# A change to a kernel

A Trainium2 kernel in raw Bass. Each change is traced through the code before it is run; then its result is given, and at the end why.

## The inputs

From the reference program:

~~~python
kernel_name = 'mk_recurrent_d2_jaxref_r4_c12e85'
~~~

The reference program's inputs, by name, type and shape:

~~~text
L0_attn_x: float32 [8, 512, 256]
L0_attn_Wq: float32 [256, 256]
L0_attn_Wk: float32 [256, 256]
L0_attn_Wv: float32 [256, 256]
L0_attn_norm_w: float32 [8, 32]
L0_attn_Wo: float32 [256, 256]
L0_attn_bo: float32 [256]
L0_attn_diff_weight: float32 []
L0_ffn_w_route: float32 [8, 256]
L0_ffn_compress: float32 [16, 256]
L0_ffn_routed: float32 [8, 256, 16]
L1_attn_W_in: float32 [3072, 256]
L1_attn_b_in: float32 [3072]
L1_attn_k_dist_emb: float32 [11, 64]
L1_attn_v_dist_emb: float32 [11, 64]
L1_attn_W_out: float32 [256, 1024]
L1_attn_b_out: float32 [256]
L1_ffn_theta: float32 [256, 256]
L1_ffn_phi: float32 [256, 256]
L1_ffn_theta_noise: float32 [256, 256]
L1_ffn_phi_noise: float32 [256, 256]
~~~

## The kernel

This version passes the check below. Parts that the changes do not touch are left out, as marked.

~~~python
from contextlib import ExitStack
import numpy as np
import concourse.bass as bass
from concourse import mybir
F32 = mybir.dt.float32
F32R = mybir.dt.float32r
I32 = mybir.dt.int32
ALU = mybir.AluOpType
ACT = mybir.ActivationFunctionType
X = mybir.AxisListType.X
P = 128
B, S, E = 8, 512, 256
KC = E // P
QT = S // P
LN_EPS = 1e-5
H0 = 8
DH0 = E // H0
F0 = DH0 // 2
HG = 4
HALF = 4
UNITS = 16
NE, R = 8, 16
# ... lines 23 to 34 stand in the diff
H1 = 16
D1 = 64
HP = H1 // 2
NREL = 8
# ... lines 39 to 41 left out
TT = TOK // P
BLK = 32
# ... lines 44 to 47 left out
def wait(eng, sem, value):
    if not (isinstance(value, int) and value <= 0):
        eng.wait_ge(sem, value)
def stand_alone(eng, passed):
    eng.sem_inc(passed, 1)
def over_batches(eng, body, before=1):
    for b in range(before):
        body(b)
# ... lines 56 to 73 stand in the diff
    jobs = []
    for slot, (kind, shift, k) in zip(SLOTS, JOBS):
        by_half = kind in ("PROJ", "M")
# ... lines 77 to 80 left out
FIRST_JOBS = [("XT", 0, 0), ("XT", 0, 1), ("PROJ", 0, 0), ("PROJ", 1, 0), ("V", 0, 0), ("V", 0, 1),
              ("PROJ", 2, 0), ("M", 0, 0)]
# ... lines 83 to 90 left out
        def sb(name, shape, dt=F32):
            return ctx.enter_context(nc.sbuf_tensor(name, shape, dt))
# ... lines 93 to 106 left out
        self.probs, self.sums, self.at, self.xb, self.xn = rooms(
            (4, HG, S), (2, HG, S), (HALF, S), (QT, E), (QT, E))
        self.work, self.ot, self.q2, self.th, self.wout, self.sq, self.kt = rooms(
            (KC * 3 * H1 * D1,), (HP, TOK), (TT, E), (TT, E), (HP, E), (2, 2 * E), (2, TOK))
# ... lines 111 to 117 left out
        self.ident = sb("ident", [P, P])
# ... lines 119 to 158 left out
def layer0(nc, io, io1, shared, x1_dram):
    with ExitStack() as ctx:
        def sb(name, shape, dt=F32):
            return ctx.enter_context(nc.sbuf_tensor(name, shape, dt))
        def bank(name):
            return ctx.enter_context(nc.psum_tensor(name, [P, 512], F32))
        def sem(name):
            return ctx.enter_context(nc.semaphore(name))
        ident = shared.ident
# ... lines 168 to 174 left out
        one_dw, neg_dw = sb("one_dw", [P, 1]), sb("neg_dw", [P, 1])
        rank8 = sb("rank8", [P, NE])
        pick = sb("pick", [P, HALF, BLK])
        mhalf = sb("mhalf", [P, QT])
# ... lines 179 to 184 stand in the diff
        qst = [sb(f"qst{i}", [P, HG, S], F32R) for i in range(HALF)]
        kst = [sb(f"kst{i}", [P, HG, S], F32R) for i in range(HALF)]
# ... lines 187 to 210 stand in the diff
        a_bank = bank("a_bank0")
        d_bank = bank("d_bank")
        misc = bank("misc0")
        first_banks = (a_bank, d_bank, misc, t_bank[0], t_bank[1])
# ... lines 215 to 220 left out
        m.x_load = sem("x_load0")
# ... lines 222 to 228 stand in the diff
        m.xt_low = sem("xt_low0")
# ... lines 230 to 236 left out
        m.vnew_ok = sem("vnew_ok0")
        m.v_ok = sem("v_ok0")
        m.lc_ok = sem("lc_ok0")
        m.s_done = sem("s_done0")
        m.max_done = sem("max_done0")
# ... lines 242 to 248 stand in the diff
        m.sum_ok = sem("sum_ok0")
        m.a_done = sem("a_done0")
        m.d_done = sem("d_done0")
        m.a_evac = sem("a_evac0")
# ... lines 253 to 259 stand in the diff
        m.ss_ok = sem("ss_ok0")
        m.ms_ok = sem("ms_ok0")
        m.rms_ok = sem("rms_ok0")
        m.ot_psum = sem("ot_psum0")
        m.ot_evac = sem("ot_evac0")
        m.prod_ok = sem("prod_ok0")
# ... lines 266 to 272 stand in the diff
        m.gate_e = sem("gate_e0")
        m.z_ok = sem("z_ok0")
        m.zt_psum = sem("zt_psum0")
# ... lines 276 to 282 left out
        m.x1_ok = sem("x1_ok0")
# ... lines 284 to 289 left out
        def x1_tile(b, t):
# ... lines 291 to 300 stand in the diff
            sp.dma_start(xb[:, :, :], io["x"][0].rearrange("(t p) c -> p t c", p=P)).then_inc(m.x_load, 16)
            for dst, src in (
                    (ident[:, :], io["ident"]), (wqk, io["wqk"].rearrange("(k p) h n -> p k h n", p=P)),
                    (wcat[:, :, :], io["wcat"].rearrange("(k p) n -> p k n", p=P)),
# ... lines 305 to 312 stand in the diff
                stand_alone(sp, m.sp_passed)
# ... lines 314 to 317 left out
            def fill_stacks(i, slot):
                sp.wait_ge(m.parked, 32 * i + 32)
                for r in range(4):
                    for side, stack, part in ((0, qst, r // 2), (1, kst, r % 2)):
# ... lines 322 to 331 stand in the diff
                sp.dma_start(xb[:, :, :], io["x"][b].rearrange("(t p) c -> p t c", p=P)).then_inc(m.x_load, 16)
# ... lines 333 to 336 left out
            def store_x1(b, t):
                sp.wait_ge(m.x1_ok, QT * b + t + 1)
                stand_alone(sp, m.sp_passed)
                sp.dma_start(x1_dram[t * P:(t + 1) * P, b, :], x1_tile(b, t)).then_inc(m.x1_stored[t % 2], 16)
# ... lines 341 to 345 left out
            def body(b):
                for hf, v_, kind, i, k in slots(b):
# ... lines 348 to 352 left out
                    if kind == "PROJ":
                        park_parts(i)
# ... lines 355 to 364 stand in the diff
                    if kind == "PROJ":
# ... lines 366 to 369 left out
                return out
# ... lines 371 to 377 stand in the diff
            shared.load_last(sp, io1)
# ... lines 379 to 383 left out
        def _(pe):
            pe.wait_ge(m.w_load, 16 * LOADS)
            def job(kind, i, k, bank):
# ... lines 387 to 399 left out
                if kind == "V":
                    if k == 0:
                        pe.wait_ge(m.xt_sum, i + 1)
                    for kc in range(KC):
                        mm = pe.matmul(bank[:, 0:WCAT], xt[:, kc, k * P:(k + 1) * P], wcat[:, kc, :],
# ... lines 405 to 416 stand in the diff
                        mm = pe.transpose(bank[:, t * P:(t + 1) * P], dt_[:, t * P:(t + 1) * P], ident[:, :])
                    mm.then_inc(m.td_psum, 1)
                if kind == "TA":
                    pe.wait_ge(m.a_evac, HALF * (i + 1))
                    for hf in range(HALF):
# ... lines 422 to 428 stand in the diff
                if kind == "ZT":
                    pe.wait_ge(m.z_ok, i + 1)
# ... lines 431 to 440 left out
            def score_max(n, w, slot, i):
# ... lines 442 to 445 left out
                pe.matmul(s_bank[S_BANK[w]][:, :], qst[slot][0:MROW, j, c * P:(c + 1) * P], kst[slot][0:MROW, j, :],
# ... lines 447 to 453 stand in the diff
                          qst[slot][0:MROW + MROWS, j, :], start=True, stop=True).then_inc(m.t_done, 1)
            def value_step(b, hf, c):
# ... lines 456 to 462 left out
                for h in range(HG):
                    mm = pe.matmul(a_bank[BLK * h:BLK * h + BLK, :],
# ... lines 465 to 478 stand in the diff
                nonlocal prev
                wait(pe, *drained(*prev))
                job(kind, i, k, misc)
                prev = (kind, i, 0 if kind in ("PROJ", "M") else k)
# ... lines 483 to 485 left out
            def first_job(n):
# ... lines 487 to 492 left out
                job(kind, i, i if kind == "PROJ" else k, first_banks[n % len(first_banks)])
            for n in range(len(FIRST_JOBS) - 2):
# ... lines 495 to 501 stand in the diff
                if n == UNITS + 2:
# ... lines 503 to 510 stand in the diff
                nonlocal prev
                last = isinstance(b, int) and b >= B - 1
# ... lines 513 to 516 left out
                for hf in range(HALF):
                    for w in range(UNITS):
# ... lines 519 to 523 left out
                        if w % 4 == 3:
                            step = 4 * hf + w // 4 - LAG
                            if step >= 0:
# ... lines 527 to 544 stand in the diff
            for n, (kind, i, k) in enumerate(LAST_JOBS):
# ... lines 546 to 552 left out
        def _(act):
            act.wait_ge(m.w_load, 16 * LOADS)
            act.activation(wqk_h[:, :, :, :], wqk, ACT.Copy).then_inc(m.wsplit, 1)
            def exp_tile(b, hf, w):
                g = HALF * UNITS * b + UNITS * hf + w
                act.wait_ge(m.t_done, g + 1)
# ... lines 559 to 568 stand in the diff
                    act.wait_ge(m.xt_psum, KC * i + k + 1)
                    if k == 0:
                        wait(act, m.proj_psum, 4 * i)
                        wait(act, m.xt_sum, i)
                    act.activation(xt_h[:, k, :], bank[:, :], ACT.Copy).then_inc(m.xt_high, 1)
                if kind == "PROJ":
                    act.wait_ge(m.proj_psum, i + 1)
                    wait(act, m.parked, 32 * i)
# ... lines 577 to 594 stand in the diff
                    act.activation(th[:, k, :], o[:, k, :], ACT.Square, accum_out=ss[:, k:k + 1]).then_inc(m.ss_ok, 1)
                if kind == "OT":
                    act.wait_ge(m.ot_psum, KC * i + k + 1)
                    wait(act, m.wf_psum, QT * i)
                    act.activation(ot[:, k, :], bank[:, :], ACT.Copy).then_inc(m.ot_evac, 1)
                if kind == "ZT":
                    act.wait_ge(m.zt_psum, i + 1)
                    act.activation(zt[:, :], bank[:, :], ACT.Copy).then_inc(m.zt_evac, 1)
                if kind == "WF":
                    act.wait_ge(m.wf_psum, QT * i + k + 1)
                    if k == 0:
                        act.wait_ge(m.ss_ok, QT * (i + 1))
                    act.activation(th[:, k, :], bank[:, E:2 * E], ACT.Tanh).then_inc(m.tanh_ok, 1)
# ... lines 608 to 620 stand in the diff
                for hf in range(HALF):
# ... lines 622 to 652 stand in the diff
            def norm_stats(b, tiles):
# ... lines 654 to 656 left out
            def norm_ends(b):
                dve.wait_ge(m.stats, QT * (b + 1))
                wait(dve, m.veps_ok, b)
# ... lines 660 to 682 stand in the diff
            for kc in range(KC):
                dve.tensor_scalar(wo[:, kc, :], wo[:, kc, :], normw[:, kc:kc + 1], one_dw[:, 0:1], ALU.mult,
                                  ALU.mult).then_inc(m.fold, 1)
            dve.tensor_scalar(bo[:, :], bo[:, :], one_dw[:, 0:1], None, ALU.mult).then_inc(m.fold, 1)
# ... lines 687 to 693 stand in the diff
                    dve.wait_ge(m.xt_high, KC * i + k + 1)
                    dve.tensor_tensor(xt_l[:, k, :], bank[:, :], xt_h[:, k, :].bitcast(F32),
                                      ALU.subtract).then_inc(m.xt_low, 1)
                if kind == "PROJ":
# ... lines 698 to 739 stand in the diff
                    wait(dve, m.x1_ok, QT * (i - 1) + k + 1)
                    dve.scalar_tensor_tensor(s_[:, k, :], bank[:, 0:E], rms[:, k:k + 1], bo[:, :],
# ... lines 742 to 748 stand in the diff
                lg = lc[:, :, 0:NE]
                w8 = rank8[:, :].unsqueeze(1).to_broadcast([P, QT, NE])
# ... lines 751 to 771 left out
            def gate_end(b):
# ... lines 773 to 779 left out
                dve.tensor_tensor(gt[:, 4, :, :], gt[:, 1, :, :], wide(7), ALU.mult).then_inc(m.gate, 1)
                dve.wait_ge(m.gate, n + 4)
# ... lines 782 to 794 stand in the diff
                if kind == "PROJ" and i < 2:
                    zero_rows(i)
# ... lines 797 to 804 stand in the diff
                jobs = layer0_jobs(b)
                for hf in range(HALF):
                    for w in range(UNITS):
# ... lines 808 to 831 stand in the diff
            over_batches(dve, body, 2)
# ... lines 833 to 838 left out
        def _(pool):
            def rstd_of(b):
# ... lines 841 to 862 stand in the diff
                pool.tensor_tensor(xt[:, :, :], xt_h[:, :, :].bitcast(F32), xt_l[:, :, :].bitcast(F32),
                                   ALU.add).then_inc(m.xt_sum, 1)
            def rms_of(b):
                pool.wait_ge(m.ss_ok, QT * (b + 1))
                wait(pool, m.wf_gate, QT * b)
                stand_alone(pool, m.pool_passed)
                pool.tensor_scalar(ms[:, :], ss[:, :], 1.0 / E, EPS32, ALU.mult, ALU.add).then_inc(m.ms_ok, 1)
                pool.wait_ge(m.ms_ok, b + 1)
                pool.tensor_tensor(rms[:, :], ms[:, :], mhalf[:, :], ALU.pow).then_inc(m.rms_ok, 1)
            def residual(b, k):
                pool.wait_ge(m.wf_gate, QT * b + k + 1)
                pool.tensor_tensor(g_[:, k, :], s_[:, k, :], g_[:, k, :], ALU.mult).then_inc(m.prod_ok, 1)
                pool.wait_ge(m.prod_ok, QT * b + k + 1)
                if k == 0:
                    pool.wait_ge(m.xr_load, 16 * (b + 1))
                if not (isinstance(b, int) and b >= B - 1):
                    wait(pool, m.x1_stored[k % 2], 16 * (QT // 2 * b + k // 2))
                pool.tensor_tensor(x1_tile(b, k), xr[:, k, :], g_[:, k, :], ALU.add).then_inc(m.x1_ok, 1)
# ... lines 881 to 916 stand in the diff
def layer1_steps():
    steps = [("V", k) for k in range(2 * TT)] + [("Q", 0), ("K", 0)]
# ... lines 919 to 931 left out
        def sb(name, shape, dt=F32):
            return ctx.enter_context(nc.sbuf_tensor(name, shape, dt))
        def banks(name, n=1):
            return ctx.enter_context(nc.psum_tensor(name, [P, n, 512], F32))
        def sem(name):
            return ctx.enter_context(nc.semaphore(name))
# ... lines 938 to 945 left out
        ident, apart, own, kdx = shared.ident, shared.apart, shared.own, shared.kdx
# ... lines 947 to 950 left out
        xb, xn, xr = sb("xb1", [P, TT, E]), sb("xn1", [P, TT, E]), sb("xr1", [P, TT, E])
        stat, mv = sb("stat1", [P, TT, 6]), sb("mv1", [P, TT, 2])
        veps, rstd = sb("veps1", [P, TT]), sb("rstd1", [P, TT])
# ... lines 954 to 965 left out
        sq, q2, th = shared.sq, shared.q2, shared.th
# ... lines 967 to 994 left out
        m.rstd_ok = sem("rstd_ok1")
        m.xn_ok = sem("xn_ok1")
        m.xt_psum = sem("xt_psum1")
# ... lines 998 to 1005 left out
        m.v_ok = sem("v_ok1")
# ... lines 1007 to 1306 left out
            def normalise(i):
                dve.wait_ge(m.rstd_ok, i + 1)
                wait(dve, m.xt_psum, KC * i)
                for t in range(TT):
                    ins = dve.tensor_scalar(xn[:, t, :], xb[:, t, :], mv[:, t, 0:1], rstd[:, t:t + 1],
                                            ALU.subtract, ALU.mult)
                ins.then_inc(m.xn_ok, 1)
# ... lines 1314 to 1520 left out
def layout1(a):
# ... lines 1522 to 1544 left out
    return {k: np.ascontiguousarray(v) for k, v in out.items()}
def layout0(a):
# ... lines 1547 to 1556 stand in the diff
        "wcat": np.concatenate([a["L0_attn_Wv"].T, a["L0_ffn_w_route"].T, a["L0_ffn_compress"].T], axis=1),
# ... lines 1558 to 1560 left out
        "dw": a["L0_attn_diff_weight"].reshape(1),
        "routed": a["L0_ffn_routed"].transpose(0, 2, 1).reshape(NE * R, E),
# ... lines 1563 to 1569 stand in the diff
    x1 = nc.dram_tensor("x1", [S, B, E], F32).ap()
# ... lines 1571 to 1579 left out
    arrays, io = {}, []
# ... lines 1581 to 1589 left out
~~~

## The check

Each version is built for the chip and then run in the instruction-level simulator with its race detector on. The run must end, and the outputs must be finite and agree with the reference within bounds. A version can fail by a data race, a semaphore race, a deadlock, NaN or inf, wrong values, a read of memory that it has not written, or a refusal by the build. The simulator fills memory that was never written with NaN and refuses most reads of bytes that still belong to an earlier tile. The race detector takes semaphore waits and drains, with what follows from them, as order. Queue order serves between TensorE's matmuls and transposes, except in the row-tile case below; on another engine it does not order a compute instruction's write after an earlier compute instruction's read, whatever the distance. It also counts as data races, when nothing orders them, two engines on one PSUM bank and 32-partition quadrant, reads included; two matmuls from different row tiles of one tiling mode into one bank and quadrant; and two Pool instructions in which different Q7 cores both read or both write the same 16 partitions, the cores being counted from each operand's start partition. A wait on an engine's compute instruction covers its earlier compute instructions. Most reads of SBUF or PSUM bytes last written under another tensor's name are refused, padding included.

## Change 1, to the kernel above

~~~diff
--- before.py
+++ after.py
@@ -23,12 +23,12 @@
 WCAT = E + NE + R
 STACK = 4 * F0
 MROW = 96
-MROWS = 2 * HG
-LEAD = 24
+MROWS = 2
+LEAD = 28
 S_BANK = [w % 3 for w in range(UNITS - 1)] + [1]
 S_BACK = [next(d for d in range(1, UNITS) if S_BANK[w - d] == S_BANK[w]) for w in range(UNITS)]
-D_PARTS = ((0, 0), (1, 1), (2, 0), (3, 1), (3, 0))
-SUMS = 11
+PAIRS = 2
+SUMS = PAIRS * HALF
 LAG = 2
 SCALE0 = float(F0) ** -0.5
 EPS32 = float(np.finfo(np.float32).eps)
@@ -56,18 +56,20 @@
     with eng.Fori(before, B - 1) as b:
         body(b)
     body(B - 1)
-SLOTS = ((0, 1), (0, 4), (0, 6), (0, 9), (0, 11), (0, 14),
-         (1, 0), (1, 1), (1, 4), (1, 5), (1, 7), (1, 9), (1, 10), (1, 13),
-         (2, 0), (2, 3), (2, 5), (2, 8), (2, 10), (2, 11), (2, 14),
-         (3, 1), (3, 5), (3, 7), (3, 9), (3, 13))
-JOBS = (("PROJ", 3, 0), ("V", 0, 2), ("V", 0, 3), ("M", 1, 0), ("XT", 1, 0), ("XT", 1, 1), ("TD", -1, 0),
-        ("TA", -1, 0), ("TA", -1, 1), ("TA", -1, 2), ("TA", -1, 3), ("M", 2, 0), ("PROJ", 4, 0), ("V", 1, 0),
-        ("PROJ", 5, 0), ("OT", -1, 0), ("OT", -1, 1), ("ZT", -1, 0), ("M", 3, 0), ("WF", -1, 0), ("WF", -1, 1),
-        ("PROJ", 6, 0), ("WF", -1, 2), ("WF", -1, 3), ("M", 4, 0), ("V", 1, 1))
-STATS, NORMS = ((0, 2), (0, 3)), ((0, 6), (0, 9))
-NORM_ENDS, VALUES_COPY = (0, 3), (0, 7)
-GATE, GATE_END, GATED = (1, 15), (3, 6), (3, 15)
-SUM_STEP, LATE_SUMS, EVAC_STEP = 9, (2, 8), 7
+SLOTS = ((0, 1), (0, 2), (0, 5), (0, 6), (0, 12), (0, 14), (0, 15),
+         (1, 0), (1, 1), (1, 2), (1, 4), (1, 5), (1, 6), (1, 13),
+         (2, 0), (2, 4), (2, 5), (2, 6), (2, 8), (2, 10), (2, 13),
+         (3, 1), (3, 4), (3, 6), (3, 8), (3, 13))
+JOBS = (("PROJ", 3, 0), ("V", 0, 2), ("V", 0, 3), ("M", 1, 1), ("XT", 1, 0), ("XT", 1, 1), ("TD", -1, 0),
+        ("PROJ", 4, 0), ("TA", -1, 0), ("TA", -1, 1), ("TA", -1, 2), ("TA", -1, 3), ("M", 2, 0), ("V", 1, 0),
+        ("PROJ", 5, 0), ("OT", -1, 0), ("OT", -1, 1), ("M", 3, 1), ("ZT", -1, 0), ("WF", -1, 0), ("WF", -1, 1),
+        ("PROJ", 6, 0), ("WF", -1, 2), ("M", 4, 0), ("WF", -1, 3), ("V", 1, 1))
+assert len(SLOTS) == len(JOBS) and tuple(sorted(SLOTS)) == SLOTS
+STATS, NORMS = ((0, 2), (0, 3)), ((0, 9), (0, 10))
+NORM_ENDS, VALUES_COPY = (0, 3), (0, 8)
+GATE, GATE_EXP, GATE_END = (0, 14), (1, 2), (2, 15)
+SQUARES = ((2, 0), (2, 1), (2, 2), (2, 3))
+SUM_STEPS, EVAC_STEP, DEVAC = (3, 11), 7, (0, 13)
 def layer0_jobs(b):
     nxt = not (isinstance(b, int) and b >= B - 1)
     prv = not (isinstance(b, int) and b < 1)
@@ -179,6 +181,7 @@
         xb, xn = shared.xb, shared.xn
         stat, mv = sb("stat", [P, QT, 6]), sb("mv", [P, QT, 2])
         veps, rstd = sb("veps", [P, QT]), sb("rstd", [P, QT])
+        negm, nmr = sb("negm", [P, QT]), sb("nmr", [P, QT])
         xt = sb("xt", [P, KC, S])
         xt_h, xt_l = sb("xt_h", [P, KC, S], F32R), sb("xt_l", [P, KC, S], F32R)
         qk_h, qk_l = sb("qk_h", [P, S], F32R), sb("qk_l", [P, S], F32R)
@@ -187,24 +190,24 @@
         vnew = sb("vnew", [P, QT, WCAT])
         v = sb("v", [P, QT, E])
         lc = sb("lc", [P, QT, NE + R])
-        negmax = sb("negmax", [P, 2, QT, HG])
-        msplit = sb("msplit", [P, QT, 2, HG], F32R)
-        mrow = sb("mrow", [P, S], F32R)
+        negmax = sb("negmax", [P, 2, HG, QT])
+        mh, ml = sb("mh", [HG * QT, P], F32R), sb("ml", [HG * QT, P], F32R)
         probs = shared.probs
-        which = probs[:, 0, :, :]
         sums = shared.sums
         wqk = sums[:, 0, 0:2, :].rearrange("p a (k n) -> p a k n", k=HALF)
         at = shared.at
         dt_ = sb("dt", [P, S])
         rec = sb("rec", [P, QT, HALF, HG])
-        an = sb("an", [P, HALF, HG, DH0])
         o = sb("o", [P, QT, E])
         ss, ms, rms = sb("ss", [P, QT]), sb("ms", [P, QT]), sb("rms", [P, QT])
         ot = sb("ot", [P, KC, S])
         gt = sb("gt", [P, 8, QT, NE])
         gs = sb("gs", [P, 8, QT])
         z, zt = sb("z", [P, QT, NE, R]), sb("zt", [P, S])
-        th, s_, g_ = sb("th", [P, QT, E]), sb("s_", [P, QT, E]), sb("g_", [P, QT, E])
+        th, sg = sb("th", [P, QT, E]), sb("sg", [P, 2, QT, E])
+        s_, g_ = sg[:, 0, :, :], sg[:, 1, :, :]
+        an = sg[:, :, :, :].rearrange("p a b (s h e) -> p (a b s) h e", s=2, h=HG).rearrange(
+            "p (t s) h e -> p t s h e", t=QT)
         xr, x1o = sb("xr", [P, QT, E]), sb("x1o", [P, 2, E])
         s_bank = [bank("s_bank0"), bank("s_bank1"), bank("s_bank2")]
         t_bank = [bank("t_bank0"), bank("t_bank1")]
@@ -222,7 +225,9 @@
         m.stats = sem("stats0")
         m.aggr = sem("aggr0")
         m.veps_ok = sem("veps_ok0")
+        m.negm_ok = sem("negm_ok0")
         m.rstd_ok = sem("rstd_ok0")
+        m.nmr_ok = sem("nmr_ok0")
         m.xn_ok = sem("xn_ok0")
         m.xt_psum = sem("xt_psum0")
         m.xt_high = sem("xt_high0")
@@ -242,7 +247,6 @@
         m.m_high = sem("m_high0")
         m.m_low = sem("m_low0")
         m.m_psum = sem("m_psum0")
-        m.m_evac = sem("m_evac0")
         m.m_placed = sem("m_placed0")
         m.t_done = sem("t_done0")
         m.exp_done = sem("exp_done0")
@@ -253,7 +257,6 @@
         m.d_evac = sem("d_evac0")
         m.td_psum = sem("td_psum0")
         m.recip_ok = sem("recip_ok0")
-        m.rec_ok = sem("rec_ok0")
         m.ta_psum = sem("ta_psum0")
         m.an_ok = sem("an_ok0")
         m.o_ok = sem("o_ok0")
@@ -266,7 +269,6 @@
         m.zeros = sem("zeros0")
         m.zeros_late = sem("zeros_late0")
         m.mhalf_ok = sem("mhalf_ok0")
-        m.which_ok = sem("which_ok0")
         m.fold = sem("fold0")
         m.gate = sem("gate0")
         m.gate_d = sem("gate_d0")
@@ -291,10 +293,11 @@
             return o[:, t, :] if isinstance(b, int) and b >= B - 1 else x1o[:, t % 2, :]
         def drained(kind, i, k):
             return {"XT": (m.xt_low, KC * i + k + 1), "PROJ": (m.qk_low, i + 1), "V": (m.vnew_ok, QT * i + k + 1),
-                    "M": (m.m_evac, i + 1), "TD": (m.recip_ok, i + 1), "TA": (m.an_ok, QT * i + k + 1),
+                    "M": (m.m_low, i + 1), "TD": (m.recip_ok, i + 1), "TA": (m.an_ok, QT * i + k + 1),
                     "OT": (m.ot_evac, KC * i + k + 1), "ZT": (m.zt_evac, i + 1),
                     "WF": (m.wf_gate, QT * i + k + 1)}[kind]
-        LOADS = 11
+        LOADS = 10
+        GATES = 17
         block = ctx.enter_context(nc.Block())
         @block.sync
         def _(sp):
@@ -305,8 +308,7 @@
                     (wo[:, :, :], io["wo"].rearrange("(k p) n -> p k n", p=P)),
                     (normw[:, :], io["normw"]), (routed[:, :], io["routed"]),
                     (bo[:, :], io["bo"].partition_broadcast(P)), (dw[:, :], io["dw"].partition_broadcast(P)),
-                    (rank8[:, :], io["rank8"].partition_broadcast(P)), (pick[:, :, :], io["pick"]),
-                    (which[MROW:MROW + MROWS], io["which"])):
+                    (rank8[:, :], io["rank8"].partition_broadcast(P)), (pick[:, :, :], io["pick"])):
                 sp.dma_start(dst, src).then_inc(m.w_load, 16)
             def park_parts(i):
                 sp.wait_ge(m.qk_high, i + 1)
@@ -322,10 +324,11 @@
                         src = park[part, 64 * side:64 * side + 64, :].rearrange("(h f) q -> f h q", f=F0)
                         sp.dma_start(stack[slot][F0 * r:F0 * r + F0, :, :].bitcast(F32), src).then_inc(m.stacked, 16)
             def place_max(i, slot):
-                sp.wait_ge(m.m_evac, i + 1)
-                sp.dma_start(qst[slot][MROW:MROW + MROWS, :, :].bitcast(F32),
-                             mrow[MROW:MROW + MROWS, :].bitcast(F32).unsqueeze(1).to_broadcast([MROWS, HG, S])
-                             ).then_inc(m.m_placed, 16)
+                rows = [qst[slot][MROW + a:MROW + a + 1, :, :].rearrange("p h q -> p (h q)").bitcast(F32) for a in range(MROWS)]
+                sp.wait_ge(m.m_high, i + 1)
+                sp.dma_start(rows[0], mh[:, :].bitcast(F32)).then_inc(m.m_placed, 16)
+                sp.wait_ge(m.m_low, i + 1)
+                sp.dma_start(rows[1], ml[:, :].bitcast(F32)).then_inc(m.m_placed, 16)
             def load_x(b):
                 wait(sp, m.xn_ok, QT * b)
                 stand_alone(sp, m.sp_passed)
@@ -355,10 +358,15 @@
                         fill_stacks(i, k)
                     if kind == "M":
                         place_max(i, k)
-                    if kind == "WF" and k < QT - 1:
-                        store_x1(i, k)
+                        if hf == 2 and not (isinstance(b, int) and b < 1):
+                            store_x1(b - 1, 0)
+                    if kind == "PROJ" and hf == 3 and not (isinstance(b, int) and b < 1):
+                        store_x1(b - 1, 1)
+                if isinstance(b, int) and b >= B - 1:
+                    store_x1(b - 1, 1)
                 if not (isinstance(b, int) and b < 1):
-                    store_x1(b - 1, QT - 1)
+                    store_x1(b - 1, 2)
+                    store_x1(b - 1, 3)
             def slots(b):
                 out = [(0, -1, "START", 0, 0)]
                 for (hf, v_), kind, i, k in layer0_jobs(b):
@@ -371,7 +379,7 @@
             over_batches(sp, body, 2)
             load_residual(B - 1)
             sp.wait_ge(m.a_done, 16 * B)
-            sp.wait_ge(m.d_done, len(D_PARTS) * B)
+            sp.wait_ge(m.d_done, SUMS * B)
             sp.wait_ge(m.xt_psum, KC * B)
             shared.load_first(sp, io1)
             sp.wait_ge(m.ta_psum, QT * B)
@@ -405,12 +413,9 @@
                                        start=(kc == 0), stop=(kc == KC - 1))
                     mm.then_inc(m.v_psum, 1)
                 if kind == "M":
-                    pe.wait_ge(m.m_low, i + 1)
-                    for c in range(QT):
-                        mm = pe.matmul(bank[MROW:MROW + MROWS, c * P:(c + 1) * P],
-                                       msplit[:, c, :, :].bitcast(F32).rearrange("p a h -> p (a h)"),
-                                       ident[:, :], start=True, stop=True)
-                    mm.then_inc(m.m_psum, 1)
+                    pe.wait_ge(m.max_done, UNITS * (i + 1))
+                    pe.transpose(bank[0:HG * QT, 0:P], negmax[:, k, :, :].rearrange("p h c -> p (h c)"),
+                                 ident[:, :]).then_inc(m.m_psum, 1)
                 if kind == "TD":
                     pe.wait_ge(m.d_evac, i + 1)
                     for t in range(QT):
@@ -422,7 +427,7 @@
                         mm = pe.transpose(bank[:, hf * P:(hf + 1) * P], at[:, hf, k * P:(k + 1) * P], ident[:, :])
                     mm.then_inc(m.ta_psum, 1)
                 if kind == "OT":
-                    pe.wait_ge(m.o_ok, QT * (i + 1))
+                    pe.wait_ge(m.o_ok, i + 1)
                     for t in range(QT):
                         mm = pe.transpose(bank[:, t * P:(t + 1) * P], o[:, t, k * P:(k + 1) * P], ident[:, :])
                     mm.then_inc(m.ot_psum, 1)
@@ -447,7 +452,7 @@
                           start=True, stop=True).then_inc(m.s_done, 1)
             def score_exp(g, w, slot, i):
                 if w == 0:
-                    pe.wait_ge(m.m_placed, 16 * (i + 1))
+                    pe.wait_ge(m.m_placed, 16 * MROWS * (i + 1))
                 wait(pe, m.exp_done, g - 1)
                 c, j = w // 4, w % 4
                 pe.matmul(t_bank[w % 2][:, :], kst[slot][0:MROW + MROWS, j, c * P:(c + 1) * P],
@@ -465,14 +470,13 @@
                                    v[:, c, hg * P + h * DH0:hg * P + (h + 1) * DH0], probs[:, c, h, :],
                                    start=(c == 0), stop=(c == 3))
                 mm.then_inc(m.a_done, 1)
-            def denominators(b, d):
-                hf, buf = D_PARTS[d]
-                if d == 0:
+            def denominators(b, hf, pair):
+                if hf == 0 and pair == 0:
                     wait(pe, m.d_evac, b)
-                pe.wait_ge(m.sum_ok, SUMS * b + (3, 6, 9, 10, 11)[d])
+                pe.wait_ge(m.sum_ok, SUMS * b + PAIRS * hf + pair + 1)
                 for h in range(HG):
-                    mm = pe.matmul(d_bank[BLK * h:BLK * h + BLK, :], pick[:, hf, :], sums[:, buf, h, :],
-                                   start=(d == 0), stop=(d == len(D_PARTS) - 1))
+                    mm = pe.matmul(d_bank[BLK * h:BLK * h + BLK, :], pick[:, hf, :], sums[:, pair, h, :],
+                                   start=(hf == 0 and pair == 0), stop=(hf == HALF - 1 and pair == PAIRS - 1))
                 mm.then_inc(m.d_done, 1)
             prev = None
             def side(kind, i, k):
@@ -495,7 +499,7 @@
                 first_job(n)
             for n in range(LEAD):
                 if n % UNITS == 0:
-                    pe.wait_ge(m.zeros, 2 * (n // UNITS) + 2)
+                    pe.wait_ge(m.zeros, 3 * (n // UNITS) + 3)
                 score_max(n, n % UNITS, n // UNITS, n // UNITS)
                 if n == UNITS - 1:
                     first_job(len(FIRST_JOBS) - 2)
@@ -503,8 +507,7 @@
                     first_job(len(FIRST_JOBS) - 1)
             for n in range(len(FIRST_JOBS) - len(first_banks), len(FIRST_JOBS) - 1):
                 pe.wait_ge(*done(n))
-            pe.wait_ge(m.zeros_late, HALF)
-            pe.wait_ge(m.which_ok, HALF)
+            pe.wait_ge(m.zeros_late, 6)
             pe.wait_ge(m.fold, 5)
             prev = FIRST_JOBS[-1]
             def body(b):
@@ -527,18 +530,20 @@
                                 value_step(b, step // 4, step % 4)
                             elif not (isinstance(b, int) and b < 1):
                                 value_step(b - 1, (step + 16) // 4, (step + 16) % 4)
-                        if w == SUM_STEP and hf:
-                            denominators(b, hf - 1)
-                        if hf == 0 and w in LATE_SUMS and not (isinstance(b, int) and b < 1):
-                            denominators(b - 1, 3 + LATE_SUMS.index(w))
+                        if w in SUM_STEPS:
+                            pair = SUM_STEPS.index(w)
+                            if hf:
+                                denominators(b, hf - 1, pair)
+                            elif not (isinstance(b, int) and b < 1):
+                                denominators(b - 1, HALF - 1, pair)
                         for (jh, jw), kind, i, k in jobs:
                             if (jh, jw) == (hf, w):
                                 side(kind, i, (3, 0, 1, 2)[hf] if kind == "PROJ" else k)
             over_batches(pe, body, 2)
             for step in range(16 - LAG, 16):
                 value_step(B - 1, step // 4, step % 4)
-            denominators(B - 1, 3)
-            denominators(B - 1, 4)
+            for pair in range(PAIRS):
+                denominators(B - 1, HALF - 1, pair)
             wait(pe, *drained(*prev))
             pe.wait_ge(m.max_done, B * HALF * UNITS)
             pe.wait_ge(m.exp_done, B * HALF * UNITS)
@@ -559,10 +564,7 @@
                 c, j = w // 4, w % 4
                 if j == 0:
                     wait(act, m.a_done, 4 * (HALF * b + hf - 1) + c + 1)
-                    if hf:
-                        wait(act, m.sum_ok, SUMS * b + 3 * (hf - 1) + max(c, 1))
-                    else:
-                        wait(act, m.sum_ok, SUMS * (b - 1) + 10 + c // 2)
+                    wait(act, m.sum_ok, SUMS * b + PAIRS * (hf - 1) + c // 2 + 1)
                 act.activation(probs[:, c, j, :], t_bank[w % 2][:, :], ACT.Exp, scale=SCALE0).then_inc(m.exp_done, 1)
             def side(kind, i, k, bank=misc):
                 if kind == "XT":
@@ -577,18 +579,23 @@
                     act.activation(qk_h[:, :], bank[:, :], ACT.Copy).then_inc(m.qk_high, 1)
                 if kind == "V":
                     act.wait_ge(m.v_psum, QT * i + k + 1)
-                    wait(act, m.lc_ok, i)
                     act.activation(vnew[:, k, :], bank[:, 0:WCAT], ACT.Copy).then_inc(m.vnew_ok, 1)
                 if kind == "M":
                     act.wait_ge(m.m_psum, i + 1)
-                    wait(act, m.m_placed, 16 * i)
-                    act.activation(mrow[MROW:MROW + MROWS, :], bank[MROW:MROW + MROWS, :], ACT.Copy).then_inc(m.m_evac, 1)
+                    wait(act, m.m_placed, 16 * MROWS * i)
+                    act.activation(mh[:, :], bank[0:HG * QT, 0:P], ACT.Copy).then_inc(m.m_high, 1)
+                if kind == "VCOPY":
+                    wait(act, m.a_done, 16 * i)
+                    wait(act, m.z_ok, i)
+                    act.wait_ge(m.vnew_ok, QT * (i + 1))
+                    act.activation(lc[:, :, :], vnew[:, :, E:WCAT], ACT.Copy).then_inc(m.lc_ok, 1)
+                    act.activation(v[:, :, :], vnew[:, :, 0:E], ACT.Copy).then_inc(m.v_ok, 1)
                 if kind == "DEV":
-                    act.wait_ge(m.d_done, len(D_PARTS) * (i + 1))
+                    act.wait_ge(m.d_done, SUMS * (i + 1))
                     wait(act, m.td_psum, i)
                     act.activation(dt_[:, :], d_bank[:, :], ACT.Copy).then_inc(m.d_evac, 1)
                 if kind == "SQ":
-                    act.wait_ge(m.o_ok, QT * i + k + 1)
+                    act.wait_ge(m.o_ok, i + 1)
                     if k == 0:
                         wait(act, m.ms_ok, i)
                         wait(act, m.wf_gate, QT * i)
@@ -608,13 +615,22 @@
                 if kind == "GEXP":
                     act.wait_ge(m.gate_d, i + 1)
                     act.activation(gs[:, 5, :], gs[:, 4, :], ACT.Exp).then_inc(m.gate_e, 1)
+            def normalise(b, tiles):
+                act.wait_ge(m.nmr_ok, b + 1)
+                wait(act, m.xt_psum, KC * b)
+                for t in tiles:
+                    act.activation(xn[:, t, :], xb[:, t, :], ACT.Identity, scale=rstd[:, t:t + 1],
+                                   bias=nmr[:, t:t + 1]).then_inc(m.xn_ok, 1)
+            def values_out(y, hf):
+                act.wait_ge(m.a_done, 4 * (y + 1))
+                if hf % 2:
+                    act.activation(at[:, hf, :], a_bank[:, :], ACT.Copy, scale=neg_dw[:, 0:1]).then_inc(m.a_evac, 1)
+                else:
+                    act.activation(at[:, hf, :], a_bank[:, :], ACT.Copy).then_inc(m.a_evac, 1)
+            normalise(0, range(QT))
             for n, (kind, i, k) in enumerate(FIRST_JOBS):
                 side(kind, i, k, first_banks[n % len(first_banks)])
-                if (kind, k) == ("V", 1):
-                    for slot in range(HALF):
-                        act.activation(kst[slot][MROW:MROW + MROWS, :, :], which[MROW:MROW + MROWS],
-                                       ACT.Copy).then_inc(m.which_ok, 1)
-                    act.wait_ge(m.which_ok, HALF)
+            act.wait_ge(m.fold, 5)
             def body(b):
                 first = isinstance(b, int) and b < 1
                 jobs = layer0_jobs(b)
@@ -622,31 +638,33 @@
                     for w in range(UNITS):
                         exp_tile(b, hf, w)
                         if w == EVAC_STEP:
-                            if hf:
-                                act.wait_ge(m.a_done, 4 * (HALF * b + hf))
-                                if hf == 1:
-                                    wait(act, m.ta_psum, QT * b)
-                                act.activation(at[:, hf - 1, :], a_bank[:, :], ACT.Copy).then_inc(m.a_evac, 1)
-                            elif not first:
-                                act.wait_ge(m.a_done, 16 * b)
-                                act.activation(at[:, 3, :], a_bank[:, :], ACT.Copy).then_inc(m.a_evac, 1)
-                        if (hf, w) == (0, 9) and not first:
+                            if hf == 1:
+                                wait(act, m.ta_psum, QT * b)
+                            if hf or not first:
+                                values_out(HALF * b + hf - 1, (hf - 1) % HALF)
+                        if (hf, w) == VALUES_COPY:
+                            side("VCOPY", b, 0)
+                        if not (isinstance(b, int) and b >= B - 1):
+                            for n in range(2):
+                                if (hf, w) == NORMS[n]:
+                                    normalise(b + 1, (2 * n, 2 * n + 1))
+                        if (hf, w) == DEVAC and not first:
                             side("DEV", b - 1, 0)
-                        if hf == 2 and w == 2:
+                        if (hf, w) == GATE_EXP:
                             side("GEXP", b, 0)
                         for (jh, jw), kind, i, k in jobs:
                             if (jh, jw) == (hf, w):
                                 side(kind, i, k)
-                        if not first and hf == 1 and w in (3, 5, 7, 9):
-                            side("SQ", b - 1, (w - 3) // 2)
+                        if not first and (hf, w) in SQUARES:
+                            side("SQ", b - 1, SQUARES.index((hf, w)))
             over_batches(act, body, 2)
-            act.wait_ge(m.a_done, 16 * B)
-            act.activation(at[:, 3, :], a_bank[:, :], ACT.Copy).then_inc(m.a_evac, 1)
+            values_out(HALF * B - 1, HALF - 1)
             side("DEV", B - 1, 0)
             for n, (kind, i, k) in enumerate(LAST_JOBS):
                 side(kind, i, k, last_banks[n % len(last_banks)])
-                if kind == "TA":
-                    side("SQ", i, k)
+                if (kind, k) == ("TA", QT - 1):
+                    for t in range(QT):
+                        side("SQ", i, t)
         @block.vector
         def _(dve):
             dve.memset(mhalf[:, :], -0.5).then_inc(m.mhalf_ok, 1)
@@ -660,23 +678,16 @@
                 stand_alone(dve, m.dve_passed)
                 for t in range(QT):
                     dve.bn_aggr(mv[:, t, :], stat[:, t, :]).then_inc(m.aggr, 1)
-            def normalise(b, tiles):
-                dve.wait_ge(m.rstd_ok, b + 1)
-                wait(dve, m.xt_psum, KC * b)
-                for t in tiles:
-                    ins = dve.tensor_scalar(xn[:, t, :], xb[:, t, :], mv[:, t, 0:1], rstd[:, t:t + 1],
-                                            ALU.subtract, ALU.mult)
-                    ins.then_inc(m.xn_ok, 1)
             def zero_rows(i):
                 dve.memset(qst[i][STACK:MROW, :, :].bitcast(F32), 0.0).then_inc(m.zeros, 1)
                 dve.memset(kst[i][STACK:MROW, :, :].bitcast(F32), 0.0).then_inc(m.zeros, 1)
+                dve.memset(kst[i][MROW:MROW + MROWS, :, :].bitcast(F32), 1.0).then_inc(m.zeros, 1)
             norm_stats(0, range(QT))
             norm_ends(0)
             dve.wait_ge(m.w_load, 16 * LOADS)
             dve.wait_ge(m.wsplit, 1)
             dve.tensor_tensor(wqk_l[:, :, :, :], wqk, wqk_h[:, :, :, :].bitcast(F32),
                               ALU.subtract).then_inc(m.wsplit, 1)
-            normalise(0, range(QT))
             dve.tensor_scalar(one_dw[:, :], dw[:, :], -1.0, 1.0, ALU.mult, ALU.add).then_inc(m.fold, 1)
             dve.tensor_scalar(neg_dw[:, :], dw[:, :], -1.0, None, ALU.mult).then_inc(m.fold, 1)
             dve.wait_ge(m.fold, 2)
@@ -687,7 +698,7 @@
             def max_tile(n, w, i_par):
                 dve.wait_ge(m.s_done, n + 1)
                 j, c = w // 4, w % 4
-                dve.tensor_reduce(negmax[:, i_par, c, j:j + 1], s_bank[S_BANK[w]][:, :], X, ALU.max,
+                dve.tensor_reduce(negmax[:, i_par, j, c:c + 1], s_bank[S_BANK[w]][:, :], X, ALU.max,
                                   negate=True).then_inc(m.max_done, 1)
             def side(kind, i, k, bank=misc):
                 if kind == "XT":
@@ -698,42 +709,24 @@
                     dve.wait_ge(m.qk_high, i + 1)
                     wait(dve, m.parked, 32 * i)
                     dve.tensor_tensor(qk_l[:, :], bank[:, :], qk_h[:, :].bitcast(F32), ALU.subtract).then_inc(m.qk_low, 1)
-                if kind == "MS":
-                    dve.wait_ge(m.max_done, UNITS * (i + 1))
-                    wait(dve, m.m_psum, i)
-                    dve.tensor_copy(msplit[:, :, 0, :], negmax[:, k, :, :]).then_inc(m.m_high, 1)
+                if kind == "M":
                     dve.wait_ge(m.m_high, i + 1)
-                    dve.tensor_tensor(msplit[:, :, 1, :], negmax[:, k, :, :], msplit[:, :, 0, :].bitcast(F32),
+                    wait(dve, m.m_placed, 16 * MROWS * i)
+                    dve.tensor_tensor(ml[:, :], bank[0:HG * QT, 0:P], mh[:, :].bitcast(F32),
                                       ALU.subtract).then_inc(m.m_low, 1)
-                if kind == "VCOPY":
-                    dve.wait_ge(m.vnew_ok, QT * (i + 1))
-                    wait(dve, m.a_done, 16 * i)
-                    dve.tensor_copy(v[:, :, :], vnew[:, :, 0:E]).then_inc(m.v_ok, 1)
-                    dve.tensor_copy(lc[:, :, :], vnew[:, :, E:WCAT]).then_inc(m.lc_ok, 1)
                 if kind == "TD":
                     dve.wait_ge(m.td_psum, i + 1)
                     dve.reciprocal(rec[:, :, :, :].rearrange("p t s h -> p t h s"),
                                    bank[:, :].rearrange("p (t h s) -> p t h s", t=QT, h=HG)[:, :, :, 0:HALF]
                                    ).then_inc(m.recip_ok, 1)
+                if kind == "TA":
                     dve.wait_ge(m.recip_ok, i + 1)
-                    for hg in range(2):
-                        one = rec[:, :, 2 * hg + 1, :]
-                        ins = dve.tensor_scalar(one, one, neg_dw[:, 0:1], None, ALU.mult)
-                    ins.then_inc(m.rec_ok, 1)
-                if kind == "TA":
-                    dve.wait_ge(m.rec_ok, i + 1)
                     dve.wait_ge(m.ta_psum, QT * i + k + 1)
-                    wait(dve, m.o_ok, QT * i + k)
-                    if k == 0:
-                        wait(dve, m.ot_psum, KC * i)
-                        wait(dve, m.ss_ok, QT * i)
-                    dve.tensor_tensor(an[:, :, :, :], bank[:, :].rearrange("p (s h e) -> p s h e", s=HALF, h=HG),
+                    wait(dve, m.o_ok, i)
+                    wait(dve, m.x1_ok, QT * i)
+                    dve.tensor_tensor(an[:, k, :, :, :], bank[:, :].rearrange("p (s h e) -> p s h e", s=HALF, h=HG),
                                       rec[:, k, :, :].unsqueeze(3).to_broadcast([P, HALF, HG, DH0]),
                                       ALU.mult).then_inc(m.an_ok, 1)
-                    dve.wait_ge(m.an_ok, QT * i + k + 1)
-                    maps = an[:, :, :, :].rearrange("p (g i) h e -> p g i (h e)", g=2)
-                    dve.tensor_tensor(o[:, k, :].rearrange("p (g n) -> p g n", g=2), maps[:, :, 0, :],
-                                      maps[:, :, 1, :], ALU.add).then_inc(m.o_ok, 1)
                 if kind == "WF":
                     dve.wait_ge(m.tanh_ok, QT * i + k + 1)
                     dve.wait_ge(m.rms_ok, i + 1)
@@ -742,7 +735,6 @@
                                              op0=ALU.mult, op1=ALU.add).then_inc(m.s_ok, 1)
                     dve.scalar_tensor_tensor(g_[:, k, :], th[:, k, :], 1.0, bank[:, E:2 * E],
                                              op0=ALU.add, op1=ALU.mult).then_inc(m.wf_gate, 1)
-            GATES = 17
             def wide(k):
                 return gs[:, k, :].unsqueeze(2).to_broadcast([P, QT, NE])
             def gate(b):
@@ -782,13 +774,6 @@
                 dve.tensor_tensor(gt[:, 5, :, :], gt[:, 3, :, :], wide(6), ALU.mult).then_inc(m.gate, 1)
                 dve.wait_ge(m.gate, n + 5)
                 dve.tensor_tensor(gt[:, 6, :, :], gt[:, 4, :, :], gt[:, 5, :, :], ALU.add).then_inc(m.gate, 1)
-            def gated(b):
-                dve.wait_ge(m.gate, GATES * (b + 1))
-                wait(dve, m.zt_psum, b)
-                for t in range(QT):
-                    ins = dve.tensor_tensor(z[:, t, :, :], gt[:, 6, t, :].unsqueeze(2).to_broadcast([P, NE, R]),
-                                            lc[:, t, NE:NE + R].unsqueeze(1).to_broadcast([P, NE, R]), ALU.mult)
-                ins.then_inc(m.z_ok, 1)
             for n, (kind, i, k) in enumerate(FIRST_JOBS):
                 if kind in ("XT", "PROJ") and i < 2:
                     side(kind, i, k, first_banks[n % len(first_banks)])
@@ -797,8 +782,9 @@
             for n in range(LEAD):
                 max_tile(n, n % UNITS, n // UNITS % 2)
                 if n == UNITS - 1:
-                    side("MS", 0, 0)
                     side("PROJ", 2, 0, first_banks[(len(FIRST_JOBS) - 2) % len(first_banks)])
+                if n == UNITS + 2:
+                    side("M", 0, 0, first_banks[(len(FIRST_JOBS) - 1) % len(first_banks)])
             def body(b):
                 first = isinstance(b, int) and b < 1
                 last = isinstance(b, int) and b >= B - 1
@@ -808,24 +794,16 @@
                         ahead = hf * UNITS + w + LEAD
                         if not (last and ahead >= HALF * UNITS):
                             max_tile(HALF * UNITS * b + ahead, ahead % UNITS, ahead // UNITS % 2)
-                        if w == 7 and not (last and hf == 3):
-                            side("MS", HALF * b + hf + 1, (hf + 1) % 2)
                         if not last:
                             for n in range(2):
                                 if (hf, w) == STATS[n]:
                                     norm_stats(b + 1, (2 * n, 2 * n + 1))
-                                if (hf, w) == NORMS[n]:
-                                    normalise(b + 1, (2 * n, 2 * n + 1))
                             if (hf, w) == NORM_ENDS:
                                 norm_ends(b + 1)
-                        if (hf, w) == VALUES_COPY:
-                            side("VCOPY", b, 0)
                         if (hf, w) == GATE:
                             gate(b)
                         if (hf, w) == GATE_END:
                             gate_end(b)
-                        if (hf, w) == GATED:
-                            gated(b)
                         for (jh, jw), kind, i, k in jobs:
                             if (jh, jw) == (hf, w):
                                 side(kind, i, k)
@@ -841,22 +819,31 @@
                 pool.wait_ge(m.aggr, QT * (b + 1))
                 wait(pool, m.xn_ok, QT * b)
                 stand_alone(pool, m.pool_passed)
+                pool.tensor_scalar(negm[:, :], mv[:, :, 0], -1.0, None, ALU.mult).then_inc(m.negm_ok, 1)
                 pool.tensor_scalar(veps[:, :], mv[:, :, 1], LN_EPS, None, ALU.add).then_inc(m.veps_ok, 1)
                 pool.wait_ge(m.veps_ok, b + 1)
                 pool.tensor_tensor(rstd[:, :], veps[:, :], mhalf[:, :], ALU.pow).then_inc(m.rstd_ok, 1)
-            def add_chunk(b, hf, c):
-                pool.wait_ge(m.exp_done, UNITS * (HALF * b + hf) + HG * (c + 1))
-                if c == 1:
-                    wait(pool, m.d_done, len(D_PARTS) * b + max(hf - 1, 0))
-                else:
-                    pool.wait_ge(m.sum_ok, SUMS * b + 3 * hf + c - 1)
-                before = probs[:, 0, :, :] if c == 1 else sums[:, hf % 2, :, :]
-                pool.tensor_tensor(sums[:, hf % 2, :, :], before, probs[:, c, :, :], ALU.add).then_inc(m.sum_ok, 1)
-            def add_pair(b, c2):
-                pool.wait_ge(m.exp_done, UNITS * (HALF * b + 3) + 8 * (c2 + 1))
-                pool.wait_ge(m.d_done, len(D_PARTS) * b + 2 + c2)
-                pool.tensor_tensor(sums[:, 1 - c2, :, :], probs[:, 2 * c2, :, :], probs[:, 2 * c2 + 1, :, :],
+                pool.wait_ge(m.negm_ok, b + 1)
+                pool.wait_ge(m.rstd_ok, b + 1)
+                pool.tensor_tensor(nmr[:, :], negm[:, :], rstd[:, :], ALU.mult).then_inc(m.nmr_ok, 1)
+            def add_pair(b, hf, pair):
+                pool.wait_ge(m.exp_done, UNITS * (HALF * b + hf) + 8 * (pair + 1))
+                wait(pool, m.d_done, SUMS * b + PAIRS * hf + pair - 1)
+                pool.tensor_tensor(sums[:, pair, :, :], probs[:, 2 * pair, :, :], probs[:, 2 * pair + 1, :, :],
                                    ALU.add).then_inc(m.sum_ok, 1)
+            def add_maps(b):
+                pool.wait_ge(m.an_ok, QT * (b + 1))
+                wait(pool, m.ot_psum, KC * b)
+                wait(pool, m.ss_ok, QT * b)
+                maps = an[:, :, :, :, :].rearrange("p t (g i) h e -> p t g i (h e)", g=2)
+                pool.tensor_tensor(o[:, :, :].rearrange("p t (g n) -> p t g n", g=2), maps[:, :, :, 0, :],
+                                   maps[:, :, :, 1, :], ALU.add).then_inc(m.o_ok, 1)
+            def gated(b):
+                pool.wait_ge(m.gate, GATES * (b + 1))
+                wait(pool, m.zt_psum, b)
+                pool.tensor_tensor(z[:, :, :, :], gt[:, 6, :, :].unsqueeze(3).to_broadcast([P, QT, NE, R]),
+                                   lc[:, :, NE:NE + R].unsqueeze(2).to_broadcast([P, QT, NE, R]),
+                                   ALU.mult).then_inc(m.z_ok, 1)
             def add_parts(b):
                 pool.wait_ge(m.xt_low, KC * (b + 1))
                 wait(pool, m.v_psum, QT * b)
@@ -881,36 +868,48 @@
             pool.wait_ge(m.mhalf_ok, 1)
             pool.wait_ge(m.x_load, 16)
             rstd_of(0)
-            pool.wait_ge(m.rstd_ok, 1)
-            for n in range(HALF):
-                stack = (qst, kst)[n % 2][2 + n // 2]
-                pool.memset(stack[STACK:MROW, :, :].bitcast(F32), 0.0).then_inc(m.zeros_late, 1)
-                pool.wait_ge(m.zeros_late, n + 1)
-                if n == 1:
+            pool.wait_ge(m.nmr_ok, 1)
+            for n in range(2):
+                pool.memset(qst[2 + n][STACK:MROW, :, :].bitcast(F32), 0.0).then_inc(m.zeros_late, 1)
+                pool.wait_ge(m.zeros_late, 3 * n + 1)
+                pool.memset(kst[2 + n][STACK:MROW, :, :].bitcast(F32), 0.0).then_inc(m.zeros_late, 1)
+                pool.wait_ge(m.zeros_late, 3 * n + 2)
+                pool.memset(kst[2 + n][MROW:MROW + MROWS, :, :].bitcast(F32), 1.0).then_inc(m.zeros_late, 1)
+                pool.wait_ge(m.zeros_late, 3 * n + 3)
+                if n == 0:
                     add_parts(0)
                     pool.wait_ge(m.xt_sum, 1)
             def body(b):
                 first = isinstance(b, int) and b < 1
                 last = isinstance(b, int) and b >= B - 1
                 if not first:
-                    add_pair(b - 1, 1)
+                    add_pair(b - 1, 3, 1)
                 if not last:
                     rstd_of(b + 1)
-                for hf in range(HALF - 1):
-                    for c in range(1, 4):
-                        add_chunk(b, hf, c)
-                        if (hf, c) == (1, 1) and not last:
-                            add_parts(b + 1)
-                        if (hf, c) == (1, 2) and not first:
-                            rms_of(b - 1)
-                        if (hf, c) == (2, 2) and not first:
-                            residual(b - 1, 0)
-                        if (hf, c) == (2, 3) and not first:
-                            for k in range(1, QT):
-                                residual(b - 1, k)
-                add_pair(b, 0)
+                add_pair(b, 0, 0)
+                add_pair(b, 0, 1)
+                if not last:
+                    add_parts(b + 1)
+                add_pair(b, 1, 0)
+                if not first:
+                    add_maps(b - 1)
+                add_pair(b, 1, 1)
+                if not first:
+                    rms_of(b - 1)
+                add_pair(b, 2, 0)
+                if not first:
+                    residual(b - 1, 0)
+                add_pair(b, 2, 1)
+                if not first:
+                    residual(b - 1, 1)
+                gated(b)
+                add_pair(b, 3, 0)
+                if not first:
+                    residual(b - 1, 2)
+                    residual(b - 1, 3)
             over_batches(pool, body, 2)
-            add_pair(B - 1, 1)
+            add_pair(B - 1, 3, 1)
+            add_maps(B - 1)
             rms_of(B - 1)
             for k in range(QT):
                 residual(B - 1, k)
@@ -1547,10 +1546,8 @@
     def halves(w):
         return w.reshape(2, HG, 2, F0, E).transpose(4, 0, 2, 1, 3).reshape(E, HALF, HG * F0)
     pick = np.zeros((P, HALF, BLK), np.float32)
-    which = np.zeros((2, HG, HG, S), np.float32)
     for i in range(HALF):
         pick[:, i, i] = 1.0
-        which[:, i, i, :] = 1.0
     out = {
         "x": a["L0_attn_x"],
         "wqk": np.concatenate([halves(a["L0_attn_Wq"]), halves(a["L0_attn_Wk"])], axis=2),
@@ -1563,7 +1560,6 @@
         "ident": np.eye(P, dtype=np.float32),
         "rank8": np.arange(NE, 0, -1, dtype=np.float32),
         "pick": pick,
-        "which": which.reshape(MROWS, HG, S),
     }
     return {k: np.ascontiguousarray(v) for k, v in out.items()}
 def build(nc, io0, io1, out):
~~~

### Trace

1. Hunks in order.
- Constants: MROWS 8→2, LEAD 24→28, SUMS 11→8, and new SLOTS, JOBS and steps.
- Buffers: `negm`, `nmr`, `mh`, `ml` added; `msplit`, `mrow`, `which` removed; `negmax` becomes [P,2,HG,QT]; `s_`, `g_` and `an` become views of `sg`.
- Semaphores: `negm_ok`, `nmr_ok` added; `m_evac`, `which_ok`, `rec_ok` removed.
- SP: LOADS 10, `place_max` becomes two DMAs, the stores move.
- PE: M becomes a transpose, `denominators` goes by pair, the zeros waits change.
- ACT: gains `normalise`, VCOPY, the scaled `values_out`, and new SQ slots.
- DVE: loses those and writes `an[:, k]`.
- Pool: gains `nmr`, `add_maps`, `gated`, and pairwise sums.
- Host: `which` dropped.

2. Counts. SLOTS has 7+7+7+5 = 26 entries, and so does JOBS, in sorted order. The weight loads are ident, wqk, wcat, wo, normw, routed, bo, dw, rank8 and pick. That is ten, equal to `LOADS = 10`.

3. M values. `max_tile` writes `negmax[:, i_par, j, c:c+1]`, and the transpose gives row 4j+c, column p, in `bank[0:16, 0:128]`. Flattened over 16x128 that is h·512 + c·128 + p, exactly the "(h q)" row of `qst`. `kst` rows 96 and 97 hold 1.0, so `score_exp` adds mh+ml for head j alone. DVE's subtract has one PSUM input (`bank`) and one SBUF input (`mh`), and both start at partition 0. This is legal.

4. Are the ones and zeros written before PE reads them? `zero_rows` gives three increments, and PE waits 3 at n=0 and 6 at n=16. Slots 2 and 3 get three Pool memsets each, with `pool.wait_ge(m.zeros_late, ...)` between them, and PE waits 6. The matmul `qst[slot][0:98]` also needs rows 96 and 97, for which PE waits `16 * MROWS * (i + 1)`, which is 32 for the first unit. Every byte has a writer.

5. Reuse of mh, ml and `m_placed`. ACT and DVE both wait `16 * MROWS * i` before writing, so unit i's DMAs start only when all earlier ones have landed. No partial count of another unit can meet a wait. The DMA's write into `qst[slot]` follows `m_high`, which follows `m_psum`, which PE raises after the older `score_exp` reads.

6. DMA shape: the destination is [1,2048] and the source [16,128], with equal element counts. The Trainium skill chooses the DMA engine count from each pattern's own slowest dimension, which does not require equal shapes. The builder's rule is not in view, so this stays a small risk of refusal.

7. `negmax` parity with LEAD 28. In half hf, w=0..3 finishes unit hf+1 and w=4 starts unit hf+2 in the parity of unit hf. That parity's transpose was at (hf-1,6), and DVE waited `m_high` there before its subtract. The M jobs carry k=1,0,1,0 for units 1 to 4, equal to unit%2. M at w=6 needs max_done 16(i+1), reached at w=3. First M: PE issues it at n=18, and DVE drains it at n=18.

8. Sums. `add_pair` waits 8b+2hf+pair-1. The last reader of `sums[:, pair]` is denominator 8b+2(hf-1)+pair, whose completion is that same count. For (0,1,0) the value is 1; for (2,0,0) it is 15, raised at PE (0,3). The exp at hf=1, c=2 waits sum_ok 8b+2, which is pair (0,1), the reader of probs 2 and 3. At hf=0 it waits 8b-1 and 8b, the old batch's pairs. `d_bank` starts once per quadrant at (0,0) and stops at (3,1); DEV waits 8(i+1) at (0,13), after PE's w=11.

9. Normalise on ACT. mv is overwritten by `norm_ends`, which waits `veps_ok`, b; negm precedes veps on Pool, so that wait covers both reads. `rstd_of(b)` waits xn_ok 4b, so ACT has finished with rstd and nmr, and ACT's own `nmr_ok` wait orders the old read of `negm`. xb is reloaded only after xn_ok. ACT at (0,9) needs Pool's `rstd_of(b+1)`, which needs DVE at (0,3); nothing there needs ACT past w=9.

10. Could the removed `wait(act, m.lc_ok, i)` leave vnew racing? VCOPY reads vnew at (0,8), V writes it at (1,13), both on ACT, where queue order does not serve. V waits `v_psum`, raised by PE after value_step(b,0,0) at (0,11). That step reads v; its wait lies in left-out lines, though `v_ok` exists for that read. Through it the order closes, since the lc copy now precedes the v copy.

11. lc and gt. VCOPY waits `z_ok`, i, so `gated(b-1)` has read lc and gt[:,6] before lc changes. DVE's gate then follows `lc_ok`, its wait being in left-out lines; `gate_end(b)` at (2,15) follows that. z itself waits `zt_psum`, b.

12. `an` over `sg`: an[:,0] covers s_[0..1] and an[:,2] covers g_[0..1]. TA waits `wait(dve, m.x1_ok, QT * i)`, so all residuals of batch i-1 have finished, and `o_ok`, i, so the former `add_maps` has read. WF writes s_ only after tanh, which descends from OT and hence from `o_ok` i+1. Views share one tensor name. `add_maps` waits an_ok for all four tiles, and protects o by ot_psum and ss_ok. Its patterns, like those of `gated`, have three free dims, and Pool touches only SBUF.

13. Sign: `values_out` scales odd hf by `neg_dw`, the same s indices that the removed `2 * hg + 1` lines scaled. ACT waits `fold` 5 first. at is guarded at hf=1 by ta_psum 4b, raised by TA3 at (1,5) before (1,7).

14. Deadlock, middle trip b=3. Pool's order: pair(2;3,1), rstd(4), pairs (0,0),(0,1), parts, (1,0), maps(2), (1,1), rms(2), (2,0), residual 0, (2,1), residual 1, gated, (3,0), residuals 2 and 3. SQ at (2,0) needs maps, which needs TA3 at (1,5). The exp at (3,0) needs pair (2,0), after rms, after SQ at (2,3). Residual 0 needs WF0 at (2,10), residual 1 WF1 at (2,13), gated (2,15); the exps that wait behind them are at (3,8) or later. Residual 3 needs WF3 at (3,8), and the next exp needing it is (4;0,8).

15. Stores. SP stores tile 0 after M3, whose placement precedes the wait, and tile 1 after PROJ6; M4 follows with no dependence on residual 2. Residuals 2 and 3 find x1_stored of tiles 0 and 1. In the last trip PROJ6 is absent, and the added `store_x1(b - 1, 1)` supplies it. The tail: `add_maps(B - 1)` precedes rms, and ACT's four SQs follow TA3 in the job list.

16. Weighing: no printed line gives a fault. The riskiest new access is `an` laid over `s_` and `g_`, closed by `wait(dve, m.x1_ok, QT * i)`. What remains is builder acceptance of the reshaping DMA and the unseen lc and v waits. The forecast is that the version should pass.

Verdict before the run: it passes the check (chance of passing: 76 in 100).

### Result

The version passed the check. It also gave the right result on a Trainium2 chip.

## Why change 1 passed

A near version failed with a data race:

~~~text
RaceCondition: Serialization hazard (Pool instruction with Q7 core 4 writing SBUF partitions 64-79 then Pool instruction with Q7 core 0 writing SBUF partitions 64-79): the earlier instruction is Pool instruction #9 and engine Pool is only synchronized with Pool instructions through #8 when the current instruction issues; two Q7 cores both reading, or both writing, the same 16 SBUF partitions at the same time can corrupt data and hang the Pool engine (seen on trn2 hardware). Make the Pool engine wait for the earlier instruction's completion before it issues the current one.
Earlier instruction:
[cut]
~~~

From that version to this one:

~~~diff
--- before.py
+++ after.py
@@ -869,5 +869,5 @@
             pool.wait_ge(m.x_load, 16)
             rstd_of(0)
-            pool.wait_ge(m.rstd_ok, 1)
+            pool.wait_ge(m.nmr_ok, 1)
             for n in range(2):
                 pool.memset(qst[2 + n][STACK:MROW, :, :].bitcast(F32), 0.0).then_inc(m.zeros_late, 1)
~~~

The easiest place to break is Pool's start-up. `rstd_of(0)` now ends in `pool.tensor_tensor(nmr[:, :], negm[:, :], rstd[:, :], ALU.mult)`, a write over all 128 partitions from partition 0, so core 4 writes 64-79. The next Pool write is the memset of `qst[2 + n][STACK:MROW, :, :]`. F0 is 16, so STACK is 64; cores count from the operand's start, and core 0 writes 64-79.

The GPSIMD page says that consecutive Pool instructions are no barrier between Q7 cores. The message states the deciding rule: two cores must not both write the same 16 partitions unordered.

`pool.wait_ge(m.nmr_ok, 1)` closes this, because `nmr_ok` is raised by that last multiply. The near version waited for `rstd_ok`, raised one instruction earlier. That fits "only synchronized with Pool instructions through #8": #8 is likely the `rstd` pow and #9 likely the `nmr` multiply, the detail being cut.

The kernel before the change could wait on `rstd_ok` because the pow was then the last instruction of `rstd_of`. Further on, the `zeros_late` waits separate each memset from the next Pool instruction, and `pool.wait_ge(m.xt_sum, 1)` separates the add in `add_parts(0)` from the memset after it. The near version on a chip: not run.

The trace in hindsight. The pass was forecast without the check that mattered most: step 4 cites the `zeros_late` waits between the memsets, but no step compares the first memset's cores with those of the `nmr` multiply, nor quotes `pool.wait_ge(m.nmr_ok, 1)`. Step 16 therefore names another access, the overlay of `an`, as the riskiest; its closing line is real.

The result settles step 6's doubt, since the build takes the [16,128] to [1,2048] DMA and the values agree. Steps 10 and 11 rest on left-out waits, on `v_ok` and `lc_ok`; the simulator pass shows that its race detector found those orders sufficient. The chip run gave the right result, which does not by itself prove those orders.

To carry over. When a helper on Pool gains a trailing instruction, check that the wait after its call names the new last instruction's semaphore, above all where the next Pool operand starts at another partition, since the Q7 cores are counted from that start.
